# A change to a kernel

A Trainium2 kernel in raw Bass. Each change is traced through the code before it is run; then its result is given, and at the end why.

## The inputs

From the reference program:

~~~python
kernel_name = 'mk_adaln_attn_ffn_d1_seqx_r8_ba4d8b'
~~~

The reference program's inputs, by name, type and shape:

~~~text
x: float32 [8, 128, 512]
itok_B_0_23: int32 [8]
itok_B_4_50: int32 [8]
L0_cond_W: float32 [512, 512]
L0_cond_b: float32 [512]
L0_cond_lora_As: float32 [32, 512, 16]
L0_cond_lora_Bs: float32 [32, 16, 512]
L0_attn_scales_q: float32 [4, 4096]
L0_attn_scales_k: float32 [4, 1024]
L0_attn_scales_v: float32 [4, 1024]
L0_attn_scales_o: float32 [32, 512]
L0_attn_qw_q: int32 [512, 4096]
L0_attn_qw_k: int32 [512, 1024]
L0_attn_qw_v: int32 [512, 1024]
L0_attn_qw_o: int32 [4096, 512]
L0_cond2_A: float32 [64, 512, 16]
L0_cond2_B: float32 [64, 16, 512]
L0_ffn_gamma: float32 [512]
L0_ffn_beta: float32 [512]
L0_ffn_w1: float32 [512, 512]
L0_ffn_b1: float32 [512]
L0_ffn_w3: float32 [512, 512]
L0_ffn_b3: float32 [512]
~~~

## The kernel

This version passes the check below. Parts that the changes do not touch are left out, as marked.

~~~python
import concourse.bass as bass
from concourse import mybir
from contextlib import ExitStack
import numpy as np
F32 = mybir.dt.float32
F32R = mybir.dt.float32r
BF16 = mybir.dt.bfloat16
F16 = mybir.dt.float16
I32 = mybir.dt.int32
ALU = mybir.AluOpType
ACT = mybir.ActivationFunctionType
AX = mybir.AxisListType
P = 128
B = 8
D = 512
T = B * P
C = D // P
NH, NKV = 32, 8
REP = NH // NKV
R = 16
HALF = T // 2
HB = B // 2
# ... lines 23 to 35 left out
K_ID, K_COS, K_SIN, K_TRI, K_ONE, K_BLK = 0, P, 2 * P, 3 * P, 4 * P, 5 * P
# ... lines 37 to 50 left out
def build(nc, x, ids_a, ids_b, W, bias, lora_a, lora_b, sc_q, sc_k, sc_v, sc_o, qw_q, qw_k, qw_v, qw_o,
# ... lines 52 to 54 left out
    with ctx:
        ctx.enter_context(nc.allow_non_contiguous_dma(reason="a bias of 512 values, one per partition"))
        def sb(name, shape, dt=F32):
            return ctx.enter_context(nc.sbuf_tensor(name, shape, dt))
        def sem(name):
            return ctx.enter_context(nc.semaphore(name))
        consts = sb("consts", [P, K_END])
        ident, ones = consts[:, K_ID:K_ID + P], consts[:, K_ONE:K_ONE + P]
# ... lines 63 to 71 left out
        accT = sb("accT", [P, C, T])
        h_hi = sb("h_hi", [P, C, T], F16)
        h_lo = sb("h_lo", [P, C, T], F16)
        h_scaled = sb("h_scaled", [P, C, HALF])
# ... lines 76 to 96 left out
        so_cols = sb("so_cols", [P, NH, C])
        so_now = sb("so_now", [P, 2, C])
        part_out = sb("part_out", [P, T])
        sc_cols = sb("sc_cols", [P, NH + 2 * NKV, C])
# ... lines 101 to 115 left out
        ff_scale = sb("ff_scale", [P, 2, C])
        ff_inv = sb("ff_inv", [P, 2, C])
        ff_row = sb("ff_row", [P, 2, D])
# ... lines 119 to 122 left out
        low_bT = sb("low_bT", [P, C, P])
# ... lines 124 to 127 left out
        b3_col = sb("b3_col", [P, C])
# ... lines 129 to 132 left out
        lA = qT[:, 0, 0:C * P].rearrange("p (c n) -> p c n", c=C)
        lB = qT[:, 0, C * P:C * P + D]
        nA = qT[:, 1, 0:C * P].rearrange("p (c n) -> p c n", c=C)
        nB = qT[:, 1, C * P:C * P + D]
# ... lines 137 to 142 stand in the diff
        low_h = kT[:, 0:2 * P]
        q_flat = qT[:, :, :].rearrange("p a (b i) -> p (a b) i", i=D)
        y_ln = eight
        resid = [q_flat[:, b, :] for b in range(4)] + [WT[:, b, :] for b in range(4)]
# ... lines 147 to 157 left out
        pair = [ctx.enter_context(nc.psum_tensor(f"pair{n}", [P, 2, HALF], F32)) for n in range(3)]
        flow = [ctx.enter_context(nc.psum_tensor(f"flow{n}", [P, HALF], F32)) for n in range(2)]
        banks = [pair[n // 2][:, n % 2, :] for n in range(6)] + [flow[0][:, :], flow[1][:, :]]
# ... lines 161 to 165 left out
        d_sc, d_rows = sem("d_sc"), sem("d_rows")
# ... lines 167 to 173 left out
        scT_done, scT_kept = sem("scT_done"), sem("scT_kept")
# ... lines 175 to 183 left out
        diag_made, ffrow_done, ffrow_kept = sem("diag_made"), sem("ffrow_done"), sem("ffrow_kept")
# ... lines 185 to 188 left out
        step_done, act_drained, dve_drained = sem("step_done"), sem("act_drained"), sem("dve_drained")
# ... lines 190 to 196 left out
        exp_done, inv_done = sem("exp_done"), sem("inv_done")
        probs_done = [sem("probs0_done"), sem("probs1_done")]
        probsT_done, probsT_kept = sem("probsT_done"), sem("probsT_kept")
        pv_done, ctx_kept, ctx_split = sem("pv_done"), sem("ctx_kept"), sem("ctx_split")
# ... lines 201 to 206 stand in the diff
        squares_done = sem("squares_done")
        var_done, std_done, ln_done = sem("var_done"), sem("std_done"), sem("ln_done")
        scaled_done, b3_added = sem("scaled_done"), sem("b3_added")
        resT_done, res_kept = sem("resT_done"), sem("res_kept")
# ... lines 211 to 219 left out
        Q, K, V, O, VALUES = "q", "k", "v", "o", "values"
        PERIOD = [[(Q, 0), (O, 1), (Q, 1), (Q, 2), (Q, 3), (K, 0), (O, 2), (O, 3), (K, 1), (O, 0)],
                  [(Q, 0), (O, 1), (Q, 1), (Q, 2), (Q, 3), (K, 2), (O, 2), (O, 3), (K, 3), (O, 0)],
                  [(Q, 0), (O, 1), (Q, 1), (Q, 2), (Q, 3), (V, 0), (O, 2), (V, 1), (O, 3), (V, 2), (O, 0)],
                  [(Q, 0), (O, 1), (Q, 1), (Q, 2), (V, 3), (Q, 3), (O, 2), (VALUES, 0), (O, 3), (O, 0)]]
        STEPS = [(h, s) for h in range(REP) for s in PERIOD[h]]
        SKIPPED = 3
        ADDED_BY_DMA = (O, 3)
        def present(h, s, first, last):
            if first and h == 0 and s[0] == O and s[1] > 0:
                return False
            return not (last and (s[0] in (K, V, VALUES) or s[0] == Q and h >= 2))
        def added_by_dma(h, s, last):
            return s == ADDED_BY_DMA and h % REP < REP - 1 and not (last and h >= 2)
        def by_act(h, s, last):
            return s[0] != O and s[1] == 0 or added_by_dma(h, s, last)
        def dma_adds(g, h):
            return (REP - 1) * g + h
# ... lines 238 to 251 left out
        def drains_by(g, h, s, first, last):
            act = by_act(h, s, last and h >= 0)
            skipped = sum(by_act(0, (O, c), False) == act for c in range(1, C))
            group = ACT_GROUP if act else DVE_GROUP
            if h < 0:
                later = [t for t in PERIOD[h][PERIOD[h].index(s) + 1:] if by_act(h, t, False) == act]
                return group * g - (skipped + len(later))
            mine = [t for t in STEPS if present(*t, first, last) and by_act(*t, last) == act]
            done = mine.index((h, s)) + 1
            if first:
                return done
            return group * g + (done - skipped)
# ... lines 264 to 271 left out
        STEPS_LOOP = steps_by(NKV - 1, REP - 1, (O, 0), False, True)
        DRAINS_LOOP = drains_by(NKV - 1, REP - 1, (O, 0), False, True)
        Q_PAIRS = [pair[2], pair[1], pair[0], pair[2]]
        V_PAIRS = [pair[1], pair[0], pair[2], pair[1]]
        TAIL_PAIR = {1: 0, 2: 2, 3: 1}
        STRIP = 2 * R
        STRIPS = [slice(STRIP * q, STRIP * q + STRIP) for q in range(HB)]
# ... lines 279 to 281 left out
        LOW_ORDER = [2 * q + j for j in range(2) for q in range(HB)]
        def two_seqs(q):
            return slice(2 * q * P, (2 * q + 2) * P)
        SCALED = [banks[0], banks[2], banks[4], banks[6], banks[0], banks[2], banks[0], banks[2]]
        RESID = [banks[3], banks[7]] + [banks[4]] * (B - 2)
# ... lines 287 to 296 left out
        ROW_BANKS = [banks[7], banks[1]]
# ... lines 298 to 324 left out
        def flat(ap):
            return ap.rearrange("p f n -> p (f n)")
        def scale_slot(kind, n=0):
            return {K: 2, V: 3}.get(kind, n % 2)
        def seq(b):
            return slice(b * P, (b + 1) * P)
# ... lines 331 to 336 left out
        def _(sp):
# ... lines 338 to 395 left out
            def body(g, first, last, loads=True):
                for h in range(REP):
# ... lines 398 to 402 left out
                    if present(h, (Q, 3), first, last):
                        sp.wait_ge(dve_drained, drains_by(g, h, (Q, 3), first, last))
                        wait(sp, q_sin, 2 * n + 2)
                        swap(swap_q, raw_q, swapped_q)
                    if h == 1 and not last:
                        sp.wait_ge(dve_drained, drains_by(g, h, (K, 3), first, last))
# ... lines 409 to 430 left out
        def _(pool):
# ... lines 432 to 435 left out
            for j, s in enumerate((sc_k, sc_v)):
                pool.dma_start(sc_nat[0:C * NKV, (1 + j) * P:(2 + j) * P],
                             s.rearrange("g (h n) -> (g h) n", n=P)).then_inc(d_sc, 16)
            pool.dma_start(so_nat, sc_o).then_inc(d_sc, 16)
            pool.dma_start(bias_col[:, :], bias.rearrange("(c p) -> p c", p=P)).then_inc(d_bias, 16)
# ... lines 441 to 443 left out
            pool.tensor_copy(ident_h[:, :], ident).then_inc(half_made, 1)
            pool.wait_ge(scales_in_unit, 1)
            copy_scale(2, NH, early_scales)
            copy_scale(3, NH + NKV, early_scales)
            pool.tensor_copy(sc_now[:, 0:2, :], sc_cols[:, 0:2, :]).then_inc(early_scales, 1)
            def early_part(table, source, into, f, done):
                pool.tensor_tensor(per_seq(into[:, f, :]), per_seq(source), on_each_seq(table), ALU.mult).then_inc(done, 1)
            def early_add(count, f, target, parts, done):
                pool.wait_ge(early_cos, count)
                pool.wait_ge(early_sin, count)
                pool.tensor_tensor(target[:, half[f]], parts[0][:, f, :], parts[1][:, f, :], ALU.add).then_inc(done, 1)
# ... lines 455 to 460 left out
            early_part(cos, early_home(Q, 0), rope_c, 0, early_cos)
# ... lines 462 to 468 left out
            early_part(cos, early_home(Q, 1), rope_c, 1, early_cos)
# ... lines 470 to 475 left out
            copy_scale(0, 2, q_scale_set)
            def round_weights(k):
                pool.wait_ge(ff_top, k // 2 + 1)
                pool.tensor_scalar(w_nat[k], w_nat[k], ff_inv[:, k // C, k % C:k % C + 1], HALF_MAGIC, ALU.mult, ALU.add).then_inc(ff_rounded, 1)
# ... lines 480 to 486 stand in the diff
                for h in range(REP):
                    n = REP * g + h
                    ahead = not (last and h == 3)
                    def q_part(table, source, into, ready, done, f):
                        pool.wait_ge(*ready)
                        wait(pool, q_roped, 2 * n + f + 1)
                        pool.tensor_tensor(per_seq(into[:, f, :]), per_seq(source[:, f, :]), on_each_seq(table), ALU.mult).then_inc(done, 1)
                    def q_cosine(f):
                        ready = (early_added, 15) if first and h == 0 else (dve_drained, drains_by(g, h - 1, (Q, 3), first, last))
# ... lines 496 to 498 left out
                    def q_add(f):
                        pool.wait_ge(q_cos, 2 * n + f + 1)
                        pool.wait_ge(q_sin, 2 * n + f + 1)
                        pool.tensor_tensor(qT[:, (h + 1) % 2, half[f]], rope_c[:, f, :], rope_s[:, f, :], ALU.add).then_inc(q_roped, 1)
                    def k_cosine(f):
                        pool.wait_ge(swapped_k, 32 * g + 32)
                        pool.tensor_tensor(per_seq(raw_k[:, f, :]), per_seq(raw_k[:, f, :]), on_each_seq(cos), ALU.mult).then_inc(k_cos, 1)
                    def k_sine(f):
                        pool.wait_ge(swapped_k, 32 * g + 32)
                        pool.tensor_tensor(per_seq(swap_k[:, f, :]), per_seq(swap_k[:, f, :]), on_each_seq(sin), ALU.mult).then_inc(k_sin, 1)
                    def k_add(f):
# ... lines 510 to 512 left out
                        pool.tensor_tensor(kT[:, half[f]], raw_k[:, f, :], swap_k[:, f, :], ALU.add).then_inc(k_roped, 1)
                    def add_part(late):
                        _, c = ADDED_BY_DMA
                        if not added_by_dma(late, (O, c), last and late >= 0) or first and late <= 0:
                            return
                        pool.dma_start(accT[:, c, :], part_out[:, :], accum_op=ALU.add).then_inc(d_added, 16)
                    def normalise(f):
                        pool.wait_ge(inv_done, 2 * n + f + 1)
                        pr = per_seq(probs[:, 0, f, :])
                        pool.tensor_tensor(pr, pr, rowinv[:, f, :].unsqueeze(2).broadcast_to([P, HB, P]), ALU.mult).then_inc(probs_done[f], 1)
                    if h == 0 and not last:
                        copy_scale(2, NH + 1 + g, k_scale_set)
# ... lines 525 to 533 left out
                    if not (first and h == 0):
                        if not (first and h == 1):
                            pool.wait_ge(dve_drained, drains_by(g, h - 1, (O, 2), first, last))
                            if added_by_dma(h - 1, (O, 3), last and h >= 1):
                                pool.wait_ge(act_drained, drains_by(g, h - 1, (O, 3), first, last))
                                wait(pool, d_added, 16 * (dma_adds(g, h - 1) - 1))
                            if h == 1 or not added_by_dma(h - 1, (O, 3), last and h >= 1):
                                pool.wait_ge(dve_drained, drains_by(g, h - 1 if h != 1 else -1, (O, 3), first, last))
                        pool.tensor_copy(so_now[:, h % 2:h % 2 + 1, :], so_cols[:, bass.ds(n, 1), :]).then_inc(so_set, 1)
# ... lines 543 to 560 left out
                    if h == 0 and not last:
                        copy_scale(3, NH + NKV + 1 + g, v_scale_set)
# ... lines 563 to 568 left out
            for k in range(2 * C):
                spread_scale(k)
            pool.wait_ge(d_rows, 64)
            pool.wait_ge(low_centred, 1)
# ... lines 573 to 581 stand in the diff
            def add_residual(b):
                pool.wait_ge(ff_scaled[1], b + 1)
                pool.wait_ge(res_kept, b + 1)
                pool.tensor_tensor(y_out[b], probs[:, 0, b % 2, :], resid[b], ALU.add).then_inc(out_made, 1)
# ... lines 586 to 598 left out
        def _(act):
# ... lines 600 to 604 left out
            act.activation(std[:, 0:1], ident[:, 0:1], ACT.Exp).then_inc(table_set, 1)
            def keep_x(b, bank):
                act.wait_ge(xT_done, b + 1)
                act.activation(accT[:, :, seq(b)], bank.rearrange("p (c n) -> p c n", c=C), ACT.Copy).then_inc(xT_act, 1)
            def keep_W(c):
                act.wait_ge(WT_done, c + 1)
                act.activation(WT[:, :, seq(c)], banks[4 + c].rearrange("p (c n) -> p c n", c=C), ACT.Copy).then_inc(WT_act, 1)
# ... lines 612 to 615 left out
            def keep_weights(k):
                m, oc = k // C, k % C
                act.wait_ge(ffT_done, k // 2 + 1)
                act.activation(ffT[:, m, :, oc * P:(oc + 2) * P].rearrange("p c (k n) -> p c k n", k=2),
                               W_BANKS[k // 2].bitcast(F16).rearrange("p (k c n) -> p c k n", k=2, c=C),
                               ACT.Copy, bias=-HALF_ZERO).then_inc(ffT_kept, 1)
            def keep_upper(k):
# ... lines 623 to 628 left out
                act.activation(h_scaled[:, c, :], linear_bank(k), ACT.Identity, bias=bias_gained[:, c:c + 1],
                               scale=gain[:, 0:1]).then_inc(h_gained, 1)
                if k == HI_BY_ACT:
                    act.activation(h_hi[:, c, half[f]], linear_bank(k), ACT.Identity, bias=bias_gained[:, c:c + 1],
                                   scale=gain[:, 0:1]).then_inc(hi_by_act, 1)
            keep_x(4, banks[4])
            keep_x(6, banks[6])
            def dequant(dst, src, made):
                act.activation(dst, src, ACT.Copy, bias=-ZERO).then_inc(made, 1)
# ... lines 638 to 644 left out
            def early(kind, u, f, n=0):
                act.wait_ge(early_proj, 4 * u + 1)
                act.activation(early_home(kind, f), early_bank(u, 0), ACT.Copy,
                               scale=sc_now[:, scale_slot(kind, n), 0:1]).then_inc(early_first, 1)
            def early_wide(kind, u, into, n=0):
                act.wait_ge(early_proj, 4 * u + 1)
                act.activation(flat(raw(kind)[:, :, :]), flat(into[:, :, :]), ACT.Copy,
                               scale=sc_now[:, scale_slot(kind, n), 0:1]).then_inc(early_first, 1)
            def exps(n, f, bank):
                act.wait_ge(negmax_done, 2 * n + f + 1)
                for b in range(HB):
                    e = act.activation(probs[:, 0, f, seq(b)], bank[:, seq(b)], ACT.Exp,
                                       bias=negmax[:, f, b:b + 1], accum_out=rowsum[:, f, b:b + 1])
# ... lines 658 to 691 left out
            def body(g, first, last):
                for h in range(REP):
                    n = REP * g + h
                    def drain_first(kind, n):
                        act.wait_ge(step_done, steps_by(g, h, (kind, 0), first, last))
                        act.activation(flat(raw(kind)[:, :, :]), flat(pair[pair_of(h, (kind, 0), last, first)][:, :, :]), ACT.Copy,
                                       scale=sc_now[:, scale_slot(kind, h), 0:1]).then_inc(act_drained, 1)
                    def keep_turned(f):
                        act.wait_ge(probsT_done, 2 * n + f + 1)
                        act.activation(probsT[:, f, :], flow[f][:, :], ACT.Copy).then_inc(probsT_kept, 1)
# ... lines 702 to 706 left out
                    def keep_values():
                        act.wait_ge(step_done, steps_by(g, h, (VALUES, 0), first, last))
                        act.activation(v_flat, flat(pair[pair_of(h, (VALUES, 0))][:, :, :]), ACT.Copy).then_inc(act_drained, 1)
                    def seed_mask(f):
# ... lines 711 to 713 left out
                        act.activation(per_seq(flow[f][:, :]), on_each_seq(tri), ACT.Copy).then_inc(mask_seeded, 1)
                    def keep_upper_context(f):
                        act.wait_ge(pv_done, 2 * n + f + 1)
                        act.activation(ctx_hi[:, h % 2, half[f]], flow[f][:, :], ACT.Copy,
                                       scale=ctx_gain[:, 0:1]).then_inc(ctx_kept, 1)
                    def part_output():
                        _, c = ADDED_BY_DMA
                        if not present(h, (O, c), first, last) or not added_by_dma(h, (O, c), last):
                            return
                        act.wait_ge(step_done, steps_by(g, h, (O, c), first, last))
                        wait(act, d_added, 16 * (dma_adds(g, h) - 1))
                        wait(act, so_set, n)
                        act.activation(part_out[:, :], flat(pair[pair_of(h, (O, c), last, first)][:, :, :]), ACT.Copy,
                                       scale=so_now[:, (h - 1) % 2, c:c + 1]).then_inc(act_drained, 1)
                    def drain_query():
# ... lines 729 to 731 left out
                        drain_first(Q, n + 2)
                    def output_weights():
                        act.wait_ge(d_wo[h % 2], 16 * (2 * g + h // 2 + 1))
                        if not (first and h < 2):
                            act.wait_ge(step_done, steps_by(g, h - 1, (O, 3), first, last))
# ... lines 737 to 746 left out
                    if present(h, (Q, 0), first, last):
# ... lines 748 to 770 left out
                    if h == 3 and not last:
                        keep_values()
                    part_output()
                    seed_mask(1)
# ... lines 775 to 789 stand in the diff
            act.wait_ge(var_done, 1)
            act.activation(std[:, :], var[:, :], ACT.Sqrt).then_inc(std_done, 1)
            act.activation(y_inv[:, 1, 0:1], ident[:, 0:1], ACT.Gelu).then_inc(table_set, 1)
            def keep_residual(b):
                act.wait_ge(resT_done, b + 1)
                act.activation(resid[b], RESID[b], ACT.Copy).then_inc(res_kept, 1)
            def keep_yT(m, b):
                act.wait_ge(yT_done[m], b + 1)
                act.activation(y_qT[:, m, b % 2, :, :], turned_rows(m, b).rearrange("p (c n) -> p c n", c=C),
                               ACT.Copy, bias=-HALF_ZERO).then_inc(yT_kept[m], 1)
            def round_rows(m, b):
                act.wait_ge(top_found[m], b + 1)
                src = y_g[:, b % 2, :] if m else y_ln[b]
                act.activation(y_tmp[m][:, b % 2, :], src, ACT.Identity, bias=magic,
                               scale=y_inv[:, m, b:b + 1]).then_inc(rounded[m], 1)
# ... lines 805 to 810 left out
            keep_residual(0)
            keep_weights(6)
            keep_residual(1)
            round_rows(0, 0)
# ... lines 815 to 820 stand in the diff
            keep_residual(4)
            round_rows(0, 3)
            keep_yT(0, 2)
            keep_residual(5)
# ... lines 825 to 860 left out
        def _(dve):
# ... lines 862 to 868 left out
            dve.tensor_copy(ident_b[:, :], ident).then_inc(consts_made, 1)
            def find_scales(p):
                m, c = 2 * p // C, 2 * p % C
                src = (w1_nat, WT)[m][:, c:c + 2, :]
                scale, inv = ff_scale[:, m, c:c + 2], ff_inv[:, m, c:c + 2]
# ... lines 874 to 877 left out
                dve.reciprocal(inv, scale).then_inc(ff_top, 1)
            def keep_x(b, bank):
                dve.wait_ge(xT_done, b + 1)
                dve.tensor_copy(accT[:, :, seq(b)], bank.rearrange("p (c n) -> p c n", c=C)).then_inc(xT_dve, 1)
# ... lines 882 to 1019 left out
            def body(g, first, last):
                for h in range(REP):
# ... lines 1022 to 1028 left out
                    def drain(kind, j):
# ... lines 1030 to 1032 left out
                        if j == 1:
                            dve.wait_ge(act_drained, drains_by(g, 0 if kind == K else h, (kind, 0), first, last))
                        else:
                            at = {(K, 2): 0, (K, 3): 1, (V, 2): 2, (V, 3): 2}.get((kind, j), h)
                            dve.wait_ge(dve_drained, drains_by(g, at, (kind, j - 1), first, last))
                        into = flat(raw(kind)[:, :, :])
                        dve.scalar_tensor_tensor(out=into, in0=flat(pair[pair_of(h, (kind, j), last, first)][:, :, :]),
                                                 scalar=sc_now[:, scale_slot(kind, h), j:j + 1], in1=into,
                                                 op0=ALU.mult, op1=ALU.add).then_inc(dve_drained, 1)
                    def add_output(c):
                        if not present(h, (O, c), first, last) or added_by_dma(h, (O, c), last):
                            return
                        if c == 0:
                            dve.wait_ge(so_set, n + 1)
                        dve.wait_ge(step_done, steps_by(g, h, (O, c), first, last))
                        if added_by_dma(h - 1, (O, c), last and h > 0):
                            dve.wait_ge(d_added, 16 * dma_adds(g, h - 1))
                        elif not (first and (h == 0 or h == 1 and c > 0)):
                            dve.wait_ge(dve_drained, drains_by(g, h - 1, (O, c), first, last))
                        a = accT[:, c, :]
                        dve.scalar_tensor_tensor(out=a, in0=flat(pair[pair_of(h, (O, c), last, first)][:, :, :]),
                                                 scalar=so_now[:, (h if c == 0 else h - 1) % 2, c:c + 1],
                                                 in1=a, op0=ALU.mult, op1=ALU.add).then_inc(dve_drained, 1)
                    def split_context(f):
                        dve.wait_ge(ctx_kept, 2 * n + f + 1)
                        dve.scalar_tensor_tensor(out=ctx_lo[:, h % 2, half[f]], in0=flow[f][:, :], scalar=ctx_gain[:, 0:1],
                                                 in1=ctx_hi[:, h % 2, half[f]], op0=ALU.mult, op1=ALU.subtract).then_inc(ctx_split, 1)
# ... lines 1060 to 1074 left out
                    for j in range(1, C):
                        drain(*((V, 3) if h == 3 and j == 3 else (Q, j)))
# ... lines 1077 to 1081 left out
                    if h == 3:
                        drain(Q, 3)
# ... lines 1084 to 1096 left out
                    if last and h == 0:
                        dve.tensor_reduce(low_sum[:, 0:1], low_aT[:, :], AX.X, ALU.add).then_inc(low_summed, 1)
# ... lines 1099 to 1103 left out
                        drain(V, 2)
                    add_output(0)
                    if not (last and h >= 2):
                        inverse(n + 1, 0)
# ... lines 1108 to 1122 stand in the diff
                ins = dve.bn_stats(stats[:, b, :], banks[b])
                ins.then_inc(stats_done, 1)
            dve.wait_ge(stats_done, HB)
            for b in evens:
# ... lines 1127 to 1130 left out
            dve.tensor_scalar(by_parity[:, 0, :], moments[:, :, 1].rearrange("p (q j) -> p j q", j=2)[:, 0, :], EPS, None, ALU.add)
            dve.wait_ge(squares_done, HB)
            link(dve.tensor_scalar(by_parity[:, 1, :], squares[:, :], 1.0 / D, EPS, ALU.mult, ALU.add))
            dve.tensor_scalar(rstd[:, 2, :], var[:, :], 0.5, None, ALU.mult).then_inc(var_done, 1)
            dve.wait_ge(std_done, 1)
            link(dve.reciprocal(rstd[:, 0, :], std[:, :]))
            link(dve.tensor_tensor(rstd[:, 1, :], rstd[:, 0, :], rstd[:, 0, :], ALU.mult))
            link(dve.tensor_tensor(rstd[:, 1, :], rstd[:, 1, :], rstd[:, 2, :], ALU.mult))
            link(dve.tensor_scalar(rstd[:, 1, :], rstd[:, 1, :], -1.0, 1.5, ALU.mult, ALU.add))
            link(dve.tensor_tensor(rstd[:, 0, :], rstd[:, 0, :], rstd[:, 1, :], ALU.mult))
            dve.wait_ge(d_rows, 64)
            def norm(b):
                dve.wait_ge(scaled_done, b + 1)
                dve.scalar_tensor_tensor(out=y_ln[b], in0=SCALED[b], scalar=rstd[:, 0, LOW_ORDER[b]:LOW_ORDER[b] + 1], in1=rows[:, 1, :],
                                         op0=ALU.mult, op1=ALU.add).then_inc(ln_done, 1)
            def find_top(m, b):
# ... lines 1147 to 1152 left out
                link(dve.tensor_scalar(y_scale[:, m, b:b + 1], top, 1.0 / QMAX, TINY, ALU.mult, ALU.max))
                dve.reciprocal(y_inv[:, m, b:b + 1], y_scale[:, m, b:b + 1]).then_inc(top_found[m], 1)
            def scale_product(m, b):
# ... lines 1156 to 1161 left out
                dve.scalar_tensor_tensor(out=out, in0=layer_bank(m, b), scalar=y_scale[:, m, b:b + 1],
                                         in1=ff_row[:, m, :], op0=ALU.mult, op1=ALU.mult).then_inc(ff_scaled[m], 1)
            def add_residual(b):
                dve.wait_ge(ff_scaled[1], b + 1)
                dve.wait_ge(res_kept, b + 1)
                dve.tensor_tensor(y_out[b], probs[:, 0, b % 2, :], resid[b], ALU.add).then_inc(out_late, 1)
# ... lines 1168 to 1212 left out
        def _(pe):
# ... lines 1214 to 1217 left out
            def turn_x(b, bank):
# ... lines 1219 to 1221 left out
                for c in range(C):
                    mm = pe.transpose(bank[:, seq(c)], x_nat[b][:, seq(c)], ident)
                mm.then_inc(xT_done, 1)
            def lora_rows():
                for c in range(C):
                    tokens = accT[:, c, :].rearrange("p (j b n) -> p b j n", j=2, b=HB)
                    for q in range(HB):
                        mm = pe.matmul(banks[4][STRIPS[q], 0:2 * P].rearrange("p (j n) -> p j n", j=2), lA[:, c, STRIPS[q]],
# ... lines 1230 to 1232 left out
            def turn_W(o):
                pe.wait_ge(d_w[o], 16)
                for c in range(C):
                    mm = pe.transpose(banks[4 + o][:, seq(c)], W_nat[o][:, seq(c)], ident)
                mm.then_inc(WT_done, 1)
            def turn_scales():
# ... lines 1239 to 1245 left out
                for c in range(C):
                    a = P + 2 * C * NKV + NH * c
                    mm = pe.transpose(banks[6][:, a:a + NH], so_nat[:, seq(c)], ident[0:NH, 0:NH])
                mm.then_inc(scT_done, 1)
            def turn_weights(k):
# ... lines 1251 to 1253 left out
                for i in range(2):
                    for c in range(C):
                        mm = pe.transpose(bank[:, (i * C + c) * P:(i * C + c + 1) * P], halves(w_nat[k + i])[:, seq(c)], ident_h[:, :])
                mm.then_inc(ffT_done, 1)
            def linear_chunk(k, c):
                f, o = k // C, k % C
                return pe.matmul(linear_bank(k), WT[:, c, seq(o)], accT[:, c, half[f]], start=(c == 0), stop=(c == C - 1),
                                 skip_group_check=True)
            def linear(k):
                for c in range(C):
                    linear_chunk(k, c)
            def lora_round(f, s):
                wait(pe, strips_done, C * (HB * f + s))
                for o in range(C):
                    q = (o + s) % HB
                    mm = pe.matmul(linear_bank(C * f + o)[:, seq(q)], lB[STRIPS[q], seq(o)], uT[STRIPS[q], seq(f)],
                                   start=False, stop=True, skip_group_check=True)
                    mm.then_inc(strips_done, 1)
            def linear_part(k, b):
                pe.wait_ge(*kept_W(k))
                pe.wait_ge(xT_act, max(b, k) + 1)
                for c in range(C):
                    pe.matmul(linear_bank(k)[:, seq(b)], WT[:, c, seq(k)], accT[:, c, seq(b)],
                              start=(b == 0 and c == 0), stop=(c == C - 1), skip_group_check=True)
# ... lines 1278 to 1302 left out
            linear_chunk(5, 0)
            pe.wait_ge(peaks_made, 1)
            pe.transpose(banks[7][0:N_PEAKS, 0:P], peaks[:, :], ident).then_inc(peaks_turned, 1)
            linear_chunk(5, 1)
            pe.wait_ge(tops_made, 1)
            pe.matmul(banks[7][:, P:P + N_PEAKS], ones[0:N_PEAKS, :], peak_diag[:, :], start=True, stop=True).then_inc(tops_spread, 1)
            def linear_piece(k, b):
                pe.matmul(linear_bank(k)[:, seq(b)], WT[:, 0, seq(k - C)], accT[:, 0, seq(HB + b)], start=(b == 0), stop=False,
                          skip_group_check=True)
            pe.wait_ge(u_kept, 1)
# ... lines 1313 to 1320 stand in the diff
                    elif j == 0:
                        wait(pe, early_first, u)
                    else:
                        wait(pe, early_added, 3 * (u - 1) + j)
                    if u == 2:
                        pe.wait_ge(lo_made, C + j + 1)
                    w = {K: wkv[:, 0, j, :], V: wkv[:, 1, j, :]}.get(kind)
                    if w is None:
                        w = wq[:, n, j, :]
                    pe.matmul(early_bank(u, j), w, h_hi[:, j, half[f]], start=True, stop=False)
                    pe.matmul(early_bank(u, j), w, h_lo[:, j, half[f]], start=False, stop=True).then_inc(early_proj, 1)
            def scores(f, par, bank, masked=False):
                if not masked:
                    pe.matmul(bank, ident_b[:, :], on_each_seq(tri_b[:, :]), start=True, stop=False)
                for b in range(HB):
                    t = seq(HB * f + b)
                    mm = pe.matmul(bank[:, seq(b)], qT[:, par, t], kT[:, t], start=False, stop=(b == HB - 1), skip_group_check=masked)
                mm.then_inc(scores_done, 1)
            def turn_values(f, bank):
                for b in range(HB):
                    mm = pe.transpose(bank[:, seq(b)], raw_v[:, f, seq(b)], ident)
                mm.then_inc(vT_done, 1)
            def double_step(into, w, upper, lower):
                for f in range(2):
                    pe.matmul(into[:, f, :], w, upper[:, half[f]], start=True, stop=False)
                    mm = pe.matmul(into[:, f, :], w, lower[:, half[f]], start=False, stop=True)
                mm.then_inc(step_done, 1)
            def early_wide(kind, j, into):
                w = wkv[:, 1, j, :] if kind == V else wq[:, 1, j, :]
                for f in range(2):
                    pe.matmul(into[:, f, :], w, h_hi[:, j, half[f]], start=True, stop=False)
                    mm = pe.matmul(into[:, f, :], w, h_lo[:, j, half[f]], start=False, stop=True)
                mm.then_inc(early_proj, 1)
            for c in range(1, C):
                linear_chunk(4, c)
# ... lines 1356 to 1370 stand in the diff
            for c in range(1, C):
                mm = linear_chunk(7, c)
            mm.then_inc(base_done, 1)
            early_project(K, 2, 1)
            early_project(Q, 3, 1)
            pe.wait_ge(wq_made, 2)
            early_wide(Q, 0, Q_PAIRS[0])
            pe.wait_ge(early_first, 4)
            pe.wait_ge(early_added, 10)
            early_wide(Q, 1, Q_PAIRS[1])
# ... lines 1381 to 1384 left out
            early_wide(Q, 2, Q_PAIRS[2])
            pe.wait_ge(early_first, 5)
            early_wide(Q, 3, Q_PAIRS[3])
            pe.wait_ge(wv_made, 1)
            for j in range(3):
                pe.wait_ge(early_added, 13 + j)
                early_wide(V, j, V_PAIRS[j])
                if j == 0:
                    pe.wait_ge(d_na, 16 * 2 * B)
                    for c in range(C):
                        mm = pe.transpose(banks[7][:, seq(c)], nB[:, seq(c)], ident)
                    mm.then_inc(lowT_done, 1)
# ... lines 1397 to 1399 left out
            for c in range(C):
                mm = pe.transpose(banks[6][:, seq(c)], nA[:, c, :], ident)
            mm.then_inc(lowT_done, 1)
# ... lines 1403 to 1406 left out
            def body(g, first, last):
                for h in range(REP):
                    n = REP * g + h
                    def free_pair(kind, j):
                        before = before_on_pair(h, (kind, j), first, last)
                        if before is not None:
                            drained = act_drained if by_act(*before, last and before[0] >= 0) else dve_drained
                            pe.wait_ge(drained, drains_by(g, *before, first, last))
# ... lines 1415 to 1418 left out
                    def project(kind, j):
                        if not present(h, (kind, j), first, last):
                            return
                        if j == 0:
                            ready, count = {Q: (wq_made, n + 3), K: (wk_made, g + 2), V: (wv_made, g + 2)}[kind]
                            pe.wait_ge(ready, count)
                        w = {Q: wq[:, h % 2, j, :], K: wkv[:, 0, j, :], V: wkv[:, 1, j, :]}[kind]
                        free_pair(kind, j)
                        double_step(pair[pair_of(h, (kind, j), last, first)], w, h_hi[:, j, :], h_lo[:, j, :])
                    def output(c):
                        if not present(h, (O, c), first, last):
                            return
                        slot = (h if c == 0 else h - 1) % 2
                        if c == 0:
                            pe.wait_ge(wo_made, n + 1)
                            pe.wait_ge(ctx_split, 2 * n + 2)
                        free_pair(O, c)
                        double_step(pair[pair_of(h, (O, c), last, first)], wo[:, slot, seq(c)], ctx_hi[:, slot, :], ctx_lo[:, slot, :])
                    def turn_probs(f):
# ... lines 1438 to 1440 left out
                        for b in range(HB):
                            mm = pe.transpose(flow[f][:, seq(b)], probs[:, 0, f, seq(b)], ident)
                        mm.then_inc(probsT_done, 1)
                    def context(f):
                        if first and h == 0:
                            pe.wait_ge(v_kept, f + 1)
                        elif h == 0:
                            pe.wait_ge(act_drained, drains_by(g, -1, (VALUES, 0), first, last))
                        pe.wait_ge(probsT_kept, 2 * n + f + 1)
                        for b in range(HB):
                            mm = pe.matmul(flow[f][:, seq(b)], v_now[:, HB * f + b, :], probsT[:, f, seq(b)],
                                           start=(b == 0), stop=(b == HB - 1), skip_group_check=True)
                        mm.then_inc(pv_done, 1)
                    def values_ahead():
                        pe.wait_ge(dve_drained, drains_by(g, h, (V, 3), first, last))
                        free_pair(VALUES, 0)
                        into = pair[pair_of(h, (VALUES, 0))]
                        for f in range(2):
                            for b in range(HB):
                                mm = pe.transpose(into[:, f, seq(b)], raw_v[:, f, seq(b)], ident)
                        mm.then_inc(step_done, 1)
                    def scores_ahead(f):
# ... lines 1463 to 1466 left out
                        if last and h == 2:
                            pe.wait_ge(act_drained, drains_by(g, 1, (O, 3), first, last))
                        else:
                            pe.wait_ge(mask_seeded, 2 * REP * g + 2 * h + f + 1)
                        pe.wait_ge(q_roped, 2 * n + 2 + f + 1)
                        scores(f, (h + 1) % 2, score_bank(f, last and h == 2), seeded(h, last))
                    project(Q, 0)
                    if first and h == 0:
                        pe.wait_ge(early_added, 18)
                        for f in range(2):
                            turn_values(f, banks[4 + f])
                        pe.wait_ge(lowT_kept, 2)
# ... lines 1479 to 1485 stand in the diff
                        context(1)
# ... lines 1487 to 1492 stand in the diff
                        output(0)
                        continue
                    project(Q, 1)
                    turn_probs(0)
                    project(Q, 2)
                    project(*((V, 3) if h == 3 else (Q, 3)))
                    context(0)
                    project(*((K, 0), (K, 2), (V, 0), (Q, 3))[h])
                    turn_probs(1)
                    output(2)
# ... lines 1503 to 1509 left out
                    output(3)
                    scores_ahead(0)
                    if h < 3 and not (first and h == 0):
                        project(*((K, 1), (K, 3), (V, 2))[h])
# ... lines 1514 to 1540 stand in the diff
                seat = LOW_ORDER[b]
                pe.matmul(SCALED[b], low_h[STRIPS[seat // 2], seq(seat % 2)], low_gT[STRIPS[seat // 2], :], start=True, stop=True).then_inc(scaled_done, 1)
            def scaled_pair(p):
                pe.wait_ge(ln_done, 4 * p - 6)
                scaled_product(2 * p)
                scaled_product(2 * p + 1)
            def turn_residual(b):
                if b == 0:
                    pe.wait_ge(b3_added, C)
# ... lines 1550 to 1553 left out
                else:
                    pe.wait_ge(res_kept, b)
                for c in range(C):
                    mm = pe.transpose(RESID[b][:, seq(c)], accT[:, c, seq(LOW_ORDER[b])], ident)
                mm.then_inc(resT_done, 1)
            def turn_rows(m, b):
# ... lines 1560 to 1566 left out
                elif m == 1:
                    pe.wait_ge(res_kept, 1)
                for c in range(C):
                    mm = pe.transpose(turned_rows(m, b)[:, seq(c)], rounded_rows(m, b)[:, seq(c)], ident_h[:, :])
                mm.then_inc(yT_done[m], 1)
            def layer(m, b):
                pe.wait_ge(yT_kept[m], b + 1)
                if m == 0 and b >= 1:
                    pe.wait_ge(ff_scaled[0], b)
# ... lines 1576 to 1582 stand in the diff
                    mm = pe.matmul(layer_bank(m, b), y_qT[:, m, b % 2, c, :], ffT[:, m, c, :],
                                   start=(c == 0), stop=(c == C - 1))
                mm.then_inc(ff_done[m], 1)
            pe.wait_ge(low_scaled, 1)
# ... lines 1587 to 1591 left out
            pe.wait_ge(squares_done, HB - 1)
            turn_weights(4)
            turn_weights(6)
            scaled_pair(2)
# ... lines 1596 to 1601 stand in the diff
            turn_residual(4)
            turn_rows(0, 2)
            turn_residual(5)
            layer(0, 1)
# ... lines 1606 to 1652 left out
~~~

## The check

Each version is built for the chip and then run in the instruction-level simulator with its race detector on. The run must end, and the outputs must be finite and agree with the reference within bounds. A version can fail by a data race, a semaphore race, a deadlock, NaN or inf, wrong values, a read of memory that it has not written, or a refusal by the build. The simulator fills memory that was never written with NaN and refuses most reads of bytes that still belong to an earlier tile. The race detector takes semaphore waits and drains, with what follows from them, as order. Queue order serves between TensorE's matmuls and transposes, except in the row-tile case below; on another engine it does not order a compute instruction's write after an earlier compute instruction's read, whatever the distance. It also counts as data races, when nothing orders them, two engines on one PSUM bank and 32-partition quadrant, reads included; two matmuls from different row tiles of one tiling mode into one bank and quadrant; and two Pool instructions in which different Q7 cores both read or both write the same 16 partitions, the cores being counted from each operand's start partition. A wait on an engine's compute instruction covers its earlier compute instructions. Most reads of SBUF or PSUM bytes last written under another tensor's name are refused, padding included.

## Change 1, to the kernel above

~~~diff
--- before.py
+++ after.py
@@ -137,6 +137,7 @@
         uT = raw_v[:, 0, 0:2 * P]
         w_nat = [w1_nat[:, k, :] for k in range(C)] + [WT[:, k, :] for k in range(C)]
         diag = raw_k[:, :, :]
+        part_late = {1: part_out[:, :], 3: h_scaled[:, 0:2, :].rearrange("p f n -> p (f n)")}
         sc_nat = rope_c[:, 0, :]
         so_nat = rope_c[0:NH, 1, :]
         k_turned = probs[:, 1, :, :]
@@ -201,6 +202,7 @@
         mask_seeded = sem("mask_seeded")
         blank_made = sem("blank_made")
         d_added, part_made = sem("d_added"), sem("part_made")
+        part_kept = [sem("part1_kept"), sem("part3_kept")]
         so_set, mask_made, table_set = sem("so_set"), sem("mask_made"), sem("table_set")
         lowh_done, lowh_kept, low_done = sem("lowh_done"), sem("lowh_kept"), sem("low_done")
         low_summed, low_mean, low_centred, low_scaled = sem("low_summed"), sem("low_mean"), sem("low_centred"), sem("low_scaled")
@@ -480,7 +482,7 @@
             def spread_scale(k):
                 m, c = k // C, k % C
                 pool.wait_ge(ff_top, k // 2 + 1)
-                pool.tensor_scalar(diag[:, m, seq(c)], ident, ff_scale[:, m, c:c + 1], None, ALU.mult).then_inc(diag_made, 1)
+                pool.tensor_scalar(diag[:, m, seq(c)], ident, ff_scale[:, m, c:c + 1], 1.0, ALU.mult, ALU.mult).then_inc(diag_made, 1)
             pool.wait_ge(outputs_in_unit, 1)
             pool.tensor_copy(so_now[:, 0:1, :], so_cols[:, 0:1, :]).then_inc(so_set, 1)
             def body(g, first, last):
@@ -573,9 +575,10 @@
             pool.tensor_tensor(low_gT[:, :], low_aT[:, :], rows[:, 0, :], ALU.mult).then_inc(low_scaled, 1)
             round_weights(6)
             round_weights(7)
-            for c in (2, 3):
-                pool.wait_ge(lowh_done, HB * (c + 1))
-                pool.tensor_scalar(accT[:, c, :], accT[:, c, :], b3_col[:, c:c + 1], None, ALU.add).then_inc(b3_added, 1)
+            pool.wait_ge(lowh_done, HB * (C + 2))
+            pool.tensor_tensor(accT[:, 3, :], accT[:, 3, :], part_late[3], ALU.add).then_inc(part_made, 1)
+            pool.wait_ge(part_made, 1)
+            pool.tensor_scalar(accT[:, 3, :], accT[:, 3, :], b3_col[:, 3:4], 1.0, ALU.add, ALU.mult).then_inc(b3_added, 1)
             def add_bias(b):
                 pool.wait_ge(ff_scaled[0], b + 1)
                 pool.tensor_tensor(y_h[:, b % 2, :], y_h[:, b % 2, :], rows[:, 2, :], ALU.add).then_inc(b1_added, 1)
@@ -775,15 +778,25 @@
                     if h < REP - 1 and present(h + 1, (Q, 0), False, last) or h == REP - 1 and not last:
                         dequant_q(g + (h + 3) // REP, (h + 3) % REP)
             over_groups(act, body)
+            def keep_part(c, k):
+                act.wait_ge(step_done, STEPS_LOOP + c)
+                act.activation(part_late[c], flat(pair[TAIL_PAIR[c]][:, :, :]), ACT.Copy,
+                               scale=so_now[:, (NH - 1) % 2, c:c + 1]).then_inc(part_kept[k], 1)
+            def keep_scale_row(m):
+                act.wait_ge(ffrow_done, m + 1)
+                act.activation(ff_row[:, m, :], banks[7], ACT.Copy).then_inc(ffrow_kept, 1)
             keep_weights(0)
             keep_weights(2)
+            act.wait_ge(so_set, NH)
+            act.wait_ge(d_added, 16 * dma_adds(NKV - 1, 1))
+            keep_part(1, 0)
+            keep_part(3, 1)
             act.activation(std[:, 0:1], ident[:, 0:1], ACT.Sqrt).then_inc(table_set, 1)
             act.wait_ge(d_rows, 64)
-            for c in range(2):
-                act.wait_ge(ffrow_done, c + 1)
-                act.activation(ff_row[:, c, :], ROW_BANKS[c], ACT.Copy).then_inc(ffrow_kept, 1)
-                act.wait_ge(lowh_done, HB * (c + 1))
-                act.activation(accT[:, c, :], accT[:, c, :], ACT.Identity, bias=b3_col[:, c:c + 1]).then_inc(b3_added, 1)
+            act.wait_ge(lowh_done, HB * (C + 2))
+            act.activation(accT[:, 0, :], accT[:, 0, :], ACT.Identity, bias=b3_col[:, 0:1]).then_inc(b3_added, 1)
+            keep_scale_row(0)
+            act.activation(accT[:, 2, :], accT[:, 2, :], ACT.Identity, bias=b3_col[:, 2:3]).then_inc(b3_added, 1)
             for k in range(HB, B):
                 act.wait_ge(low_done, k + 1)
                 act.activation((rope_c, rope_s)[k % 2][:, k // 2 % 2, :], banks[LOW_ORDER[k]], ACT.Square, accum_out=squares[:, k - HB:k - HB + 1]).then_inc(squares_done, 1)
@@ -815,6 +828,7 @@
             keep_residual(2)
             keep_yT(0, 0)
             round_rows(0, 1)
+            keep_scale_row(1)
             keep_residual(3)
             round_rows(0, 2)
             keep_yT(0, 1)
@@ -1108,15 +1122,17 @@
                     if not (last and h >= 2):
                         maxima(n + 1, 1)
             over_groups(dve, body)
-            for i, c in enumerate(range(1, C)):
-                dve.wait_ge(step_done, STEPS_LOOP + i + 1)
-                dve.wait_ge(dve_drained, drains_by(NKV - 1, REP - 1, (O, c), False, True))
-                a = accT[:, c, :]
-                dve.scalar_tensor_tensor(out=a, in0=flat(pair[TAIL_PAIR[c]][:, :, :]), scalar=so_now[:, (NH - 1) % 2, c:c + 1],
-                                         in1=a, op0=ALU.mult, op1=ALU.add).then_inc(dve_drained, 1)
-            dve.wait_ge(lowh_done, HB * C)
+            dve.wait_ge(step_done, STEPS_LOOP + 2)
+            dve.wait_ge(dve_drained, drains_by(NKV - 1, REP - 1, (O, 2), False, True))
+            a = accT[:, 2, :]
+            dve.scalar_tensor_tensor(out=a, in0=flat(pair[TAIL_PAIR[2]][:, :, :]), scalar=so_now[:, (NH - 1) % 2, 2:3],
+                                     in1=a, op0=ALU.mult, op1=ALU.add).then_inc(dve_drained, 1)
+            dve.wait_ge(lowh_done, HB * (C + 2))
             dve.tensor_tensor(low_h.rearrange("p (j n) -> p j n", j=2), flow[0][:, 0:2 * P].rearrange("p (j n) -> p j n", j=2),
                               parity.unsqueeze(2).broadcast_to([P, 2, P]), ALU.mult).then_inc(lowh_kept, 1)
+            dve.wait_ge(d_rows, 64)
+            dve.scalar_tensor_tensor(out=accT[:, 1, :], in0=part_late[1], scalar=b3_col[:, 1:2],
+                                     in1=accT[:, 1, :], op0=ALU.add, op1=ALU.add).then_inc(b3_added, 1)
             evens = [LOW_ORDER[k] for k in range(HB)]
             for k, b in enumerate(evens):
                 dve.wait_ge(low_done, k + 1)
@@ -1313,8 +1329,8 @@
             for s in range(HB):
                 lora_round(0, s)
                 linear_piece(4, s)
-            def early_project(kind, u, f, n=0):
-                for j in range(C):
+            def early_project(kind, u, f, n=0, only=range(C)):
+                for j in only:
                     if u == 2:
                         pe.wait_ge(early_first, 2)
                         pe.wait_ge(early_added, 6)
@@ -1356,15 +1372,21 @@
             pe.wait_ge(gain_made, 1)
             for c in range(2, C):
                 linear_chunk(5, c)
+            pe.wait_ge(scT_kept, 4)
+            linear_chunk(6, 0)
             pe.wait_ge(lo_made, C)
             pe.wait_ge(wk_made, 1)
             early_project(K, 0, 0)
+            linear_chunk(7, 0)
             pe.wait_ge(wq_made, 1)
-            early_project(Q, 1, 0)
-            pe.wait_ge(scT_kept, 4)
-            linear_chunk(6, 0)
-            linear_chunk(7, 0)
-            for s in range(HB):
+            early_project(Q, 1, 0, only=[0, 1])
+            lora_round(1, 0)
+            linear_chunk(6, 1)
+            early_project(Q, 1, 0, only=[2])
+            lora_round(1, 1)
+            linear_chunk(6, 2)
+            early_project(Q, 1, 0, only=[3])
+            for s in range(2, HB):
                 lora_round(1, s)
                 if s < HB - 1:
                     linear_chunk(6, s + 1)
@@ -1479,7 +1501,8 @@
                     output(1)
                     if last and h >= 2:
                         output(2)
-                        output(3)
+                        if h == 2:
+                            output(3)
                         turn_probs(0)
                         turn_probs(1)
                         context(0)
@@ -1487,6 +1510,7 @@
                         scores_ahead(0)
                         scores_ahead(1)
                         if h == 3:
+                            output(3)
                             pe.wait_ge(exp_done, 2 * NH)
                             turn_weights(0)
                             turn_weights(2)
@@ -1514,27 +1538,42 @@
                     output(0)
                     scores_ahead(1)
             over_groups(pe, body)
-            for c in range(1, C):
+            def last_output(c):
                 if TAIL_PAIR[c] == 2:
                     pe.wait_ge(ffT_kept, 2)
                 here = [t for t in STEPS if present(*t, False, True) and pair_of(*t, True) == TAIL_PAIR[c]]
                 pe.wait_ge(dve_drained, drains_by(NKV - 1, *[t for t in here if not by_act(*t, True)][-1], False, True))
                 slot = (NH - 1) % 2
                 double_step(pair[TAIL_PAIR[c]], wo[:, slot, seq(c)], ctx_hi[:, slot, :], ctx_lo[:, slot, :])
-            for c in range(C):
-                pe.wait_ge(dve_drained, DRAINS_LOOP + c)
+            def low_rank(c, source, first=False, final=False):
                 for q in range(HB):
-                    mm = pe.matmul(flow[0][STRIPS[q], 0:2 * P], low_bT[:, c, STRIPS[q]], accT[:, c, two_seqs(q)],
-                                   start=(c == 0), stop=(c == C - 1), skip_group_check=True)
+                    mm = pe.matmul(flow[0][STRIPS[q], 0:2 * P], low_bT[:, c, STRIPS[q]], source[:, two_seqs(q)],
+                                   start=first, stop=final, skip_group_check=True)
                     mm.then_inc(lowh_done, 1)
-                if c == 1 or c == 2:
-                    pe.wait_ge(diag_made, C * c)
-                    pe.matmul(ROW_BANKS[c - 1], ones, diag[:, c - 1, :], start=True, stop=True).then_inc(ffrow_done, 1)
+            def scale_row(m):
+                pe.wait_ge(diag_made, C * (m + 1))
+                pe.matmul(banks[7], ones, diag[:, m, :], start=True, stop=True).then_inc(ffrow_done, 1)
+            pe.wait_ge(dve_drained, drains_by(NKV - 1, REP - 1, (O, 1), False, True))
+            low_rank(1, accT[:, 1, :], first=True)
+            last_output(1)
+            pe.wait_ge(dve_drained, drains_by(NKV - 1, REP - 1, (O, 3), False, True))
+            low_rank(3, accT[:, 3, :])
+            last_output(2)
+            pe.wait_ge(dve_drained, DRAINS_LOOP)
+            low_rank(0, accT[:, 0, :])
+            last_output(3)
+            pe.wait_ge(part_kept[0], 1)
+            low_rank(1, part_late[1])
+            pe.wait_ge(dve_drained, DRAINS_LOOP + 1)
+            low_rank(2, accT[:, 2, :])
+            pe.wait_ge(part_kept[1], 1)
+            low_rank(3, part_late[3], final=True)
+            scale_row(0)
             pe.wait_ge(lowh_kept, 1)
             pe.wait_ge(low_centred, 1)
             for b in LOW_ORDER:
-                if b in (1, 7):
-                    pe.wait_ge(ffrow_kept, 2)
+                if b == 7:
+                    pe.wait_ge(ffrow_kept, 1)
                 pe.matmul(banks[b], low_h[STRIPS[b // 2], seq(b % 2)], low_aT[STRIPS[b // 2], :],
                           start=True, stop=True).then_inc(low_done, 1)
             def scaled_product(b):
@@ -1576,7 +1615,7 @@
                 if m == 1 and b == 0:
                     pe.wait_ge(ln_done, HB)
                 if m == 1 and b == 1:
-                    pe.wait_ge(res_kept, 2)
+                    pe.wait_ge(ffrow_kept, 2)
                 if m == 1 and b >= 2:
                     pe.wait_ge(ff_scaled[1], b - 1)
                 for c in range(C):
@@ -1596,6 +1635,8 @@
             turn_residual(2)
             pe.wait_ge(ffT_kept, 4)
             turn_rows(0, 0)
+            pe.wait_ge(res_kept, 2)
+            scale_row(1)
             turn_residual(3)
             layer(0, 0)
             turn_rows(0, 1)
~~~

### Trace

1. The diff, in order.
- `part_late`: key 1 is `part_out` [P,1024]; key 3 is the first two chunks of `h_scaled`, flat [P,1024].
- `part_kept`: two new semaphores.
- `spread_scale`: second operation, times 1.0.
- Pool tail: bias on accT 2 and 3 becomes add of `part_late[3]` plus bias on accT 3 only, through `part_made`.
- ACT tail: `keep_part`, `keep_scale_row`, biases on accT 0 and 2. `keep_scale_row(1)` stands after `round_rows(0, 1)`.
- DVE tail: accT 2 is still accumulated; accT 1 gets part plus bias.
- PE early: `only`; linear chunks and LoRA rounds interleaved with Q projection; `scT_kept` wait earlier.
- PE body: `output(3)` of the last h=3 moved after `context(1)`.
- PE tail: six `low_rank` calls, three `last_output`, two `scale_row` into bank 7.
- `layer(1,1)` waits `ffrow_kept` 2.

2. Shapes and legality. `h_scaled` is [P,4,512], so `h_scaled[:, 0:2, :]` flattened is contiguous 1024, and `two_seqs(q)` ends at 1024 for q=3. `keep_part` flattens a pair to 1024 PSUM values, two banks, as `part_output` already does. `accT[:, 2, :]` on ACT is SBUF. The DVE `scalar_tensor_tensor` has two SBUF inputs and a scalar, all starting at partition 0. Pool operands are all SBUF. Multiplying by 1.0 changes no value.

3. Does `part_out` still feed a DMA when `keep_part(1)` writes it? DMA adds: g=0 has h=1,2; middle groups h=0,1,2; the last group h=0,1. The total is 2+18+2=22. `dma_adds(7,1)`=21+1=22, so the ACT wait is 352, the full count. Closed.

4. Is `so_now` slot 1 the right scale? One copy before the loop and one each for n=1..31 make 32, and ACT waits `so_set` NH=32. The n=31 copy goes to h%2=1, and (NH-1)%2=1. The Pool copy waits only DVE drains of h=2, nothing later on ACT. Closed.

5. Arithmetic of the low-rank product. The calls are accT1 (start), accT3, accT0, part1, accT2 after its tail drain, part3 (stop). `low_bT` chunk c is applied to accT_c plus part_c, for 1 and 3; chunk 2 is read after `DRAINS_LOOP + 1`; chunk 0 after `DRAINS_LOOP`. Each part is counted once. The start flag is set only in the first call, once per 32-partition strip, and strip q is its own quadrant. The Trainium skill (PSUM page) says the clear covers the bank on the written quadrants only, so strip q+1 does not wipe strip q. Interposed matmuls go to pairs, not `flow[0]`.

6. Is `flow[0]` free at the first call? The last readers are `keep_upper_context(0)` and `split_context(0)` of n=31. `output(0)` at h=3 waits `ctx_split` 64 on PE before the tail. Closed.

7. Step counts. `last_output(1)`, `(2)`, `(3)` are issued in that order, giving STEPS_LOOP+1, +2, +3. `keep_part(1)` waits +1, DVE waits +2, `keep_part(3)` waits +3. `last_output(2)` waits `ffT_kept` 2, which ACT makes before its `keep_part` waits. DVE's +1 drain needs only +2 steps. PE waits `part_kept[0]` after issuing `last_output(3)`. There is no cycle.

8. `lowh_done` is 6*4=24=HB*(C+2), matching all three waiting engines. At 24 PE has passed `part_kept[0]`, `part_kept[1]`, `DRAINS_LOOP + 1` and the (O,1), (O,3) drains. So accT0, accT2 on ACT, accT1 plus `part_late[1]` on DVE, and accT3 plus `part_late[3]` on Pool are all ordered after writers and after PE's reads. `b3_col`: each of the three waits `d_rows` 64 first.

9. `part_made`: is the count 1 only this increment's? The semaphore already existed. Printed `add_part` increments `d_added` and `part_output` increments `act_drained`; no printed line uses `part_made`. The Pool read-after-write on accT3 is separated by the wait on it. `b3_added`: ACT 2, DVE 1, Pool 1, total 4=C as `turn_residual(0)` waits.

10. Banks of the `low_done` loop, order 0,2,4,6,1,3,5,7. Banks 0,1 were read by `keep_part(1)`, closed by `part_kept[0]`; 2,3 by `part_kept[1]`; 4,5 by `DRAINS_LOOP + 1`; 6 by `lowh_kept` 1; 7 by `ffrow_kept` 1, awaited at b=7. ACT makes `ffrow_kept` before its `low_done` waits, so no cycle.

11. `scale_row(0)` waits `diag_made` 4. Pool makes all eight diagonals before waiting `lowh_done` 24, so both directions close.

12. `scale_row(1)` writes bank 7. RESID[1] is bank 7 and PE waits `res_kept` 2; ACT's square of bank 7 precedes in ACT order. ACT then has `round_rows(0,0)`, `keep_residual(2)`, `keep_yT(0,0)`, `round_rows(0,1)`, `keep_scale_row(1)`. The yT source was issued before `scale_row(1)`; residual 2 likewise. `layer(1,1)`, the old waiter on `res_kept` 2, now waits `ffrow_kept` 2. Does `scale_product(1,0)` read `ff_row` 1 too soon? It follows `layer(1,0)`, which waits `yT_kept[1]`, an ACT instruction; the printed m=0 work from `round_rows(0, 2)` up to `keep_yT(0,2)` already follows the row copy. Row 0 is ordered because PE waited `ffrow_kept` 1 before any layer. The waits in `scale_product` are left out.

13. Moved `output(3)`. At the last h=3 the steps are O1,O2,O3,O0 and still issue in that order, so counts hold. Between O2 and O3 PE needs `probs_done` and `probsT_kept`. Could DVE sit at `add_output(3)` before an inverse of n=31? That part of DVE's order is left out. ACT's `part_output` returns at h=3, and its `output_weights` wait concerns h-1. Bank reuse by `turn_weights(0)` on the pair of O3: `pair_of` and the helper's waits are left out; O3 preceded those transposes before too, so the only new thing is distance.

14. Early section. `linear_chunk(6,0)` starts bank 6 after `scT_kept` 4, and `linear_chunk(7,0)` starts bank 7 after `gain_made`, which follows the read of the tops. Both precede `lora_round(1,0)`, so no start clears LoRA sums. Rounds: s=0, chunk (6,1); s=1, chunk (6,2); loop s=2, chunk (6,3); s=3. `strips_done` waits 16, 20, 24, 28 stay in order, which separates the different row tiles. `only` covers j=0,1,2,3 in order, so `early_proj` counts hold. `lB` and `uT` are read earlier than before relative to the Q products, which is the safe direction. Could `scT_kept` 4 depend on an early projection? The keepers are left out; scales from the same turn are needed for the first drain anyway.

15. `h_scaled` before `keep_part(3)`: its printed writes are early, with gained h, and ACT's write follows the whole attention loop. If left-out code views it as weight storage, chunks 0 and 1 were turned before `keep_weights(0)` completed, also earlier on ACT.

16. Weighing. No printed line yields a fault. The riskiest new access is Pool's and PE's read of `part_late[3]`, closed by `pe.wait_ge(part_kept[1], 1)` and `lowh_done` 24. The residual risk is a cycle through the DVE order around the moved `output(3)` or through the earlier `scT_kept` wait. The forecast is a pass.

Verdict before the run: it passes the check (chance of passing: 80 in 100).

### Result

The version passed the check. It also gave the right result on a Trainium2 chip.

## Why change 1 passed

A near version failed with a data race:

~~~text
RaceCondition: Single-core race (core 0)
READ(so_now) without proper synchronization with prior op WRITE(so_now) which is Pool instruction #394, but this READ is only synchronized with Pool instructions through #393.
Prior Instruction I-1099 :  PL TensorCopy wait:S[dve_drained]>=230 out=[dt.float32@so_now_set+4:[[8, 128], [1, 4]]] in=[dt.float32@so_cols_set+124:[[128, 128], [1, 4]]]  update:S[so_set]++1
Current Instruction I-1830 : ACT Activation wait:S[step_done]>=309 out=[dt.float32@part_out_set:[[1024, 128], [1, 1024]]] in=[dt.float32@pair0_set:[[1024, 128], [1, 1024]], 0, dt.float32@so_now_set+5:[[8, 128], [1, 1]], 0] func=ActivationFunctionType.Copy  update:S[part1_kept]++1
~~~

From that version to this one:

~~~diff
--- before.py
+++ after.py
@@ -788,4 +788,5 @@
             keep_weights(0)
             keep_weights(2)
+            act.wait_ge(so_set, NH)
             act.wait_ge(d_added, 16 * dma_adds(NKV - 1, 1))
             keep_part(1, 0)
~~~

The weakest place is the last scale copy. Pool writes `so_now` slot 1 for n=31 from `so_cols` (offset 31*4=124). `keep_part(1, 0)` reads that slot on ACT at offset 4+1=5. Before the change DVE made this read in its tail, after `dve.wait_ge(so_set, n + 1)` in `add_output(0)`, which is 32 there, so DVE's own wait protected it.

The read now runs on ACT, whose `part_output` returns early for h=2 and h=3 of the last group. Its own last printed wait on `so_set` is therefore for 29. `step_done` at STEPS_LOOP+1 does not help: PE waits `DRAINS_LOOP`, the drain behind DVE's wait for 32, only before `low_rank(0, ...)`, after `last_output(1)`. `act.wait_ge(so_set, NH)` waits for 1+31=32 and closes the gap.

Without that line, the near version's message names this pair: the Pool TensorCopy from `so_cols_set+124` and the ACT Activation reading `so_now_set+5`, synchronized with Pool only through #393, one short of #394. The deciding rule comes from the message and the check: a cross-engine read needs a wait that covers the write. The chip run covers the passing version; no chip run of the near version is shown.

The trace in hindsight. The forecast was right. Step 4 decided it: one copy plus n=1..31 makes 32, slot 1, and ACT waits NH=32. It did not say that `step_done` fails to cover the copy; the near run shows that.

Recounted and holding: 22 DMA adds and 352, `lowh_done` 24, `b3_added` 4, `strips_done` 16 to 28. Step 14's "the safe direction" is incomplete, since an earlier read also needs its writer; PE's `u_kept` wait stands before it.

Steps 12, 13, 14 and 15 rest partly on left-out lines (`scale_product`, `inverse`, `pair_of`, the `scT_kept` keepers, uses of `h_scaled`). The pass settles their open doubts about a cycle and reuse for the simulator, and the chip run gave the right result. Step 16 named `part_late[3]` as riskiest; the near failure was at `so_now`.

To carry over. When a tail operation moves from one engine to another, list every operand, small scale columns included, and check that the new engine has waited for each one's last writer, since the old engine's earlier waits do not move with it.
